# Re-timed slot schedule of the Mamba phase: input-projection tiles, transposes, output projection and residual adds

A Trainium2 kernel in raw Bass, reviewed for correctness before it was run.

## The reference

~~~python
import numpy as np
import jax
import jax.numpy as jnp
def _softmax(x, axis=-1):
    return jax.nn.softmax(x, axis=axis)
def _gelu(x):
    return jax.nn.gelu(x, approximate=True)
def _silu(x):
    return jax.nn.silu(x)
def _sigmoid(x):
    return jax.nn.sigmoid(x)
def _layernorm(x, axis=-1, eps=1e-05):
    m = jnp.mean(x, axis=axis, keepdims=True)
    v = jnp.var(x, axis=axis, keepdims=True)
    return (x - m) / jnp.sqrt(v + eps)
def _scatter_add(tgt, idx, src, axis=0):
    return tgt.at[idx].add(src)
def _segment_sum(src, seg, n):
    return jax.ops.segment_sum(src, seg, n)
kernel_name = 'mk_perceiver_d1_seqx_r4_7b4057'
def setup_inputs(seed: int=0):
    np.random.seed(seed)
    _w = jnp.asarray
    def _rec_inputs():
        import jax
        import jax.numpy as jnp
        _rk = jax.random.key(seed)
        x = -0.0003929 + 0.9999 * jax.random.normal(jax.random.fold_in(_rk, 1), (32, 64, 512), jnp.float32)
        _lenS = 64 - jax.random.randint(jax.random.fold_in(_rk, 7), (32,), 0, max(1, 64 // 4) + 1, jnp.int32)
        _lenS2 = 256 - jax.random.randint(jax.random.fold_in(_rk, 8), (32,), 0, max(1, 256 // 4) + 1, jnp.int32)
        _ctx_2048P = jax.random.normal(jax.random.fold_in(_rk, 11), (32, 16, 512), jnp.float32)
        _ctx_2048c = jax.random.dirichlet(jax.random.fold_in(_rk, 511), 0.3 * jnp.ones((16,), jnp.float32), (32, 256))
        _ctx_2048t = jnp.einsum('bsk,bkd->bsd', _ctx_2048c, _ctx_2048P)
        _ctx_2048t = _ctx_2048t * jax.lax.rsqrt(jnp.mean(jnp.square(_ctx_2048t)) + 1e-12) * 0.953939
        ctx_2048 = -0.000514642 + 1.00011 * (_ctx_2048t + 0.3 * jax.random.normal(jax.random.fold_in(_rk, 611), (32, 256, 512), jnp.float32))
        return (x, ctx_2048)
    x, ctx_2048 = _rec_inputs()
    def _L0_xattn_setup():
        import jax, jax.numpy as jnp
        import numpy as np
        NUM_HEADS = 16
        def _qdq(x):
            s = jnp.maximum(jnp.max(jnp.abs(x), axis=-1, keepdims=True) / 127.0, 1e-08)
            return jnp.clip(jnp.round(x / s), -127.0, 127.0) * s
        key = jax.random.key(seed)
        ks = jax.random.split(key, 8)
        B, N, M, D = (2, 1024, 128, 512)
        w_std = 0.02
        return {'x': jax.random.normal(ks[0], (B, N, D), jnp.float32), 'cond': jax.random.normal(ks[1], (B, M, D), jnp.float32), 'wq': jax.random.normal(ks[2], (D, D), jnp.float32) * w_std, 'bq': jax.random.normal(ks[3], (D,), jnp.float32) * w_std, 'wkv': jax.random.normal(ks[4], (2 * D, D), jnp.float32) * w_std, 'bkv': jax.random.normal(ks[5], (2 * D,), jnp.float32) * w_std, 'wp': jax.random.normal(ks[6], (D, D), jnp.float32) * w_std, 'bp': jax.random.normal(ks[7], (D,), jnp.float32) * w_std}
    _L0_xattn_all = _L0_xattn_setup()
    _L0_xattn_in = {k: v for k, v in _L0_xattn_all.items() if k in ('wq', 'bq', 'wkv', 'bkv', 'wp', 'bp')}
    del _L0_xattn_all
    def _L0_attn_setup():
        import jax, jax.numpy as jnp
        import numpy as np
        D_MODEL = 512
        STATE = 16
        KCONV = 4
        EXPAND = 2
        D_INNER = D_MODEL * EXPAND
        EPS = 1e-05
        def _silu(v):
            return v * jax.nn.sigmoid(v)
        key = jax.random.key(seed)
        ks = jax.random.split(key, 10)
        s = 0.02
        x = jax.random.normal(ks[0], (2, 512, D_MODEL), dtype=jnp.float32)
        norm_w = jnp.ones((D_MODEL,), jnp.float32)
        in_proj_w = jax.random.normal(ks[1], (D_INNER * 2, D_MODEL), jnp.float32) * s
        conv_w = jax.random.normal(ks[2], (D_INNER, 1, KCONV), jnp.float32) * s
        conv_b = jnp.zeros((D_INNER,), jnp.float32)
        x_proj_w = jax.random.normal(ks[3], (STATE * 2 + 1, D_INNER), jnp.float32) * s
        dt_w = jax.random.normal(ks[4], (D_INNER, 1), jnp.float32) * s
        dt_b = jnp.zeros((D_INNER,), jnp.float32)
        A_log = jnp.log(jnp.broadcast_to(jnp.arange(1, STATE + 1, dtype=jnp.float32)[None, :], (D_INNER, STATE)))
        D_param = jnp.ones((D_INNER,), jnp.float32)
        out_proj_w = jax.random.normal(ks[5], (D_MODEL, D_INNER), jnp.float32) * s
        return {'x': x, 'norm_w': norm_w, 'in_proj_w': in_proj_w, 'conv_w': conv_w, 'conv_b': conv_b, 'x_proj_w': x_proj_w, 'dt_w': dt_w, 'dt_b': dt_b, 'A_log': A_log, 'D_param': D_param, 'out_proj_w': out_proj_w}
    _L0_attn_all = _L0_attn_setup()
    _L0_attn_in = {k: v for k, v in _L0_attn_all.items() if k in ('norm_w', 'in_proj_w', 'conv_w', 'conv_b', 'x_proj_w', 'dt_w', 'dt_b', 'A_log', 'D_param', 'out_proj_w')}
    del _L0_attn_all
    def _L0_ffn_setup():
        import jax, jax.numpy as jnp
        import numpy as np
        EPS = 1e-08
        def _rmsnorm(x, g):
            return g * (x * jax.lax.rsqrt(jnp.mean(x * x, axis=-1, keepdims=True) + EPS))
        def _act_quant(x):
            scale = 127.0 / jnp.clip(jnp.max(jnp.abs(x), axis=-1, keepdims=True), 0.0001, None)
            y = jnp.clip(jnp.round(x * scale), -128, 127) / scale
            return x + jax.lax.stop_gradient(y - x)
        def _ternary_quant(w):
            s = jnp.mean(jnp.abs(w))
            wq = jnp.round(jnp.tanh(w / (s + EPS))) * jnp.arctanh(s)
            return w + jax.lax.stop_gradient(wq - w)
        def _linear_bit(x, w, g):
            xq = _act_quant(_rmsnorm(x, g))
            wq = _ternary_quant(w)
            return jnp.einsum('bsd,od->bso', xq, wq)
        key = jax.random.key(seed)
        k = jax.random.split(key, 4)
        B, S, D, H = (4, 512, 512, 2048)
        std_up = float(np.sqrt(2.0 / (D + H)))
        std_dn = float(np.sqrt(2.0 / (H + D)))
        return {'x': jax.random.normal(k[0], (B, S, D), dtype=jnp.float32), 'w1': jax.random.normal(k[1], (H, D), dtype=jnp.float32) * std_up, 'g1': jnp.ones((D,), dtype=jnp.float32), 'w2': jax.random.normal(k[2], (H, D), dtype=jnp.float32) * std_up, 'g2': jnp.ones((D,), dtype=jnp.float32), 'w3': jax.random.normal(k[3], (D, H), dtype=jnp.float32) * std_dn, 'g3': jnp.ones((H,), dtype=jnp.float32)}
    _L0_ffn_all = _L0_ffn_setup()
    _L0_ffn_in = {k: v for k, v in _L0_ffn_all.items() if k in ('w1', 'g1', 'w2', 'g2', 'w3', 'g3')}
    del _L0_ffn_all
    return {'x': x, 'ctx_2048': ctx_2048, 'L0_xattn_wq': _L0_xattn_in['wq'], 'L0_xattn_bq': _L0_xattn_in['bq'], 'L0_xattn_wkv': _L0_xattn_in['wkv'], 'L0_xattn_bkv': _L0_xattn_in['bkv'], 'L0_xattn_wp': _L0_xattn_in['wp'], 'L0_xattn_bp': _L0_xattn_in['bp'], 'L0_attn_norm_w': _L0_attn_in['norm_w'], 'L0_attn_in_proj_w': _L0_attn_in['in_proj_w'], 'L0_attn_conv_w': _L0_attn_in['conv_w'], 'L0_attn_conv_b': _L0_attn_in['conv_b'], 'L0_attn_x_proj_w': _L0_attn_in['x_proj_w'], 'L0_attn_dt_w': _L0_attn_in['dt_w'], 'L0_attn_dt_b': _L0_attn_in['dt_b'], 'L0_attn_A_log': _L0_attn_in['A_log'], 'L0_attn_D_param': _L0_attn_in['D_param'], 'L0_attn_out_proj_w': _L0_attn_in['out_proj_w'], 'L0_ffn_w1': _L0_ffn_in['w1'], 'L0_ffn_g1': _L0_ffn_in['g1'], 'L0_ffn_w2': _L0_ffn_in['w2'], 'L0_ffn_g2': _L0_ffn_in['g2'], 'L0_ffn_w3': _L0_ffn_in['w3'], 'L0_ffn_g3': _L0_ffn_in['g3']}
def reference(x, ctx_2048, L0_xattn_wq, L0_xattn_bq, L0_xattn_wkv, L0_xattn_bkv, L0_xattn_wp, L0_xattn_bp, L0_attn_norm_w, L0_attn_in_proj_w, L0_attn_conv_w, L0_attn_conv_b, L0_attn_x_proj_w, L0_attn_dt_w, L0_attn_dt_b, L0_attn_A_log, L0_attn_D_param, L0_attn_out_proj_w, L0_ffn_w1, L0_ffn_g1, L0_ffn_w2, L0_ffn_g2, L0_ffn_w3, L0_ffn_g3):
    import jax
    import jax.numpy as jnp
    def _L0_xattn_ref(x, cond, wq, bq, wkv, bkv, wp, bp):
        import jax, jax.numpy as jnp
        import numpy as np
        NUM_HEADS = 16
        def _qdq(x):
            s = jnp.maximum(jnp.max(jnp.abs(x), axis=-1, keepdims=True) / 127.0, 1e-08)
            return jnp.clip(jnp.round(x / s), -127.0, 127.0) * s
        B, N, C = x.shape
        M = cond.shape[1]
        H = NUM_HEADS
        Dh = C // H
        q = _qdq(x) @ _qdq(wq).T + bq
        kv = cond @ wkv.T + bkv
        k, v = jnp.split(kv, 2, axis=-1)
        q = q.reshape(B, N, H, Dh)
        k = k.reshape(B, M, H, Dh)
        v = v.reshape(B, M, H, Dh)
        scale = 1.0 / np.sqrt(Dh)
        attn = jax.nn.softmax(jnp.einsum('bnhd,bmhd->bhnm', q, k) * scale, axis=-1)
        o = jnp.einsum('bhnm,bmhd->bnhd', attn, v).reshape(B, N, C)
        out = _qdq(o) @ _qdq(wp).T + bp
        return out
    def _L0_attn_ref(x, norm_w, in_proj_w, conv_w, conv_b, x_proj_w, dt_w, dt_b, A_log, D_param, out_proj_w):
        import jax, jax.numpy as jnp
        import numpy as np
        D_MODEL = 512
        STATE = 16
        KCONV = 4
        EXPAND = 2
        D_INNER = D_MODEL * EXPAND
        EPS = 1e-05
        def _silu(v):
            return v * jax.nn.sigmoid(v)
        residual = x
        xn = x * jax.lax.rsqrt(jnp.mean(x * x, axis=-1, keepdims=True) + EPS) * norm_w
        xz = jnp.einsum('bld,ed->ble', xn, in_proj_w)
        x_inner, z = jnp.split(xz, 2, axis=-1)
        xc = jnp.transpose(x_inner, (0, 2, 1))
        xc = jax.lax.conv_general_dilated(xc, conv_w, window_strides=(1,), padding=[(KCONV - 1, 0)], dimension_numbers=('NCH', 'OIH', 'NCH'), feature_group_count=D_INNER)
        xc = xc + conv_b[None, :, None]
        xc = _silu(jnp.transpose(xc, (0, 2, 1)))
        x_ssm = jnp.einsum('bld,ed->ble', xc, x_proj_w)
        dt = jax.nn.softplus(x_ssm[..., -1:] * dt_w[:, 0] + dt_b)
        B_p = x_ssm[..., :STATE]
        C_p = x_ssm[..., STATE:2 * STATE]
        A = -jnp.exp(A_log)
        batch = x.shape[0]
        h0 = jnp.zeros((batch, D_INNER, STATE), x.dtype)
        def step(h, inp):
            dt_t, B_t, C_t, u_t = inp
            dA = jnp.exp(dt_t[..., None] * A)
            h = dA * h + (dt_t * u_t)[..., None] * B_t[:, None, :]
            y_t = jnp.sum(h * C_t[:, None, :], axis=-1) + D_param * u_t
            return (h, y_t)
        seq_first = lambda a: jnp.swapaxes(a, 0, 1)
        _, ys = jax.lax.scan(step, h0, (seq_first(dt), seq_first(B_p), seq_first(C_p), seq_first(xc)))
        y = jnp.swapaxes(ys, 0, 1)
        y = y * _silu(z)
        return jnp.einsum('ble,de->bld', y, out_proj_w) + residual
    def _L0_ffn_ref(x, w1, g1, w2, g2, w3, g3):
        import jax, jax.numpy as jnp
        import numpy as np
        EPS = 1e-08
        def _rmsnorm(x, g):
            return g * (x * jax.lax.rsqrt(jnp.mean(x * x, axis=-1, keepdims=True) + EPS))
        def _act_quant(x):
            scale = 127.0 / jnp.clip(jnp.max(jnp.abs(x), axis=-1, keepdims=True), 0.0001, None)
            y = jnp.clip(jnp.round(x * scale), -128, 127) / scale
            return x + jax.lax.stop_gradient(y - x)
        def _ternary_quant(w):
            s = jnp.mean(jnp.abs(w))
            wq = jnp.round(jnp.tanh(w / (s + EPS))) * jnp.arctanh(s)
            return w + jax.lax.stop_gradient(wq - w)
        def _linear_bit(x, w, g):
            xq = _act_quant(_rmsnorm(x, g))
            wq = _ternary_quant(w)
            return jnp.einsum('bsd,od->bso', xq, wq)
        swish = jax.nn.silu(_linear_bit(x, w1, g1))
        x_v = _linear_bit(x, w2, g2)
        h = swish * x_v
        return _linear_bit(h, w3, g3)
    x = x + _L0_xattn_ref(_layernorm(x, axis=-1), ctx_2048, L0_xattn_wq, L0_xattn_bq, L0_xattn_wkv, L0_xattn_bkv, L0_xattn_wp, L0_xattn_bp)
    x = x + _L0_attn_ref(_layernorm(x, axis=-1), L0_attn_norm_w, L0_attn_in_proj_w, L0_attn_conv_w, L0_attn_conv_b, L0_attn_x_proj_w, L0_attn_dt_w, L0_attn_dt_b, L0_attn_A_log, L0_attn_D_param, L0_attn_out_proj_w)
    x = x + _L0_ffn_ref(_layernorm(x, axis=-1), L0_ffn_w1, L0_ffn_g1, L0_ffn_w2, L0_ffn_g2, L0_ffn_w3, L0_ffn_g3)
    return x
_drawn_inputs = setup_inputs
def setup_inputs(seed=0):
    import zlib
    import numpy as np
    out = dict(_drawn_inputs(seed))
    spreads = {'L0_attn_norm_w': (1.0, 0.6),
     'L0_attn_conv_b': (0.0, 0.494),
     'L0_attn_dt_b': (0.0, 0.8),
     'L0_attn_D_param': (1.0, 0.6),
     'L0_ffn_g1': (1.0, 0.6),
     'L0_ffn_g2': (1.0, 0.6),
     'L0_ffn_g3': (1.0, 0.6)}
    factors = {'L0_xattn_wq': 3.858,
     'L0_xattn_bq': 62.36,
     'L0_xattn_bkv': 3.455,
     'L0_attn_in_proj_w': 4.527,
     'L0_attn_conv_w': 7.063,
     'L0_attn_x_proj_w': 8.0,
     'L0_attn_dt_w': 8.0,
     'L0_attn_A_log': 8.0,
     'L0_attn_out_proj_w': 4.356,
     'L0_ffn_w1': 8.0,
     'L0_ffn_w2': 8.0,
     'L0_ffn_w3': 8.0}
    for name, (base, spread) in spreads.items():
        noise = np.random.default_rng([zlib.crc32(name.encode()), seed]).standard_normal(out[name].shape)
        drawn = base * np.exp(spread * noise) if base else spread * noise
        out[name] = jnp.asarray(drawn.astype(out[name].dtype))
    for name, factor in factors.items():
        out[name] = (out[name] * factor).astype(out[name].dtype)
    return out
~~~

## The kernel before

This version passed the check below.

Parts that the change does not touch are left out, as marked.

~~~python
from contextlib import ExitStack
import concourse.bass as bass
from concourse import mybir
F32 = mybir.dt.float32
BF16 = mybir.dt.bfloat16
F32R = mybir.dt.float32r
ALU = mybir.AluOpType
ACT = mybir.ActivationFunctionType
AX = mybir.AxisListType
P = 128
D = 512
B, L, LC = 32, 64, 256
NT = B * L
H, DH = 16, 32
DI = 1024
NS = 16
KC = 4
F = 2048
DC = D // P
U = NT // P
BU = P // L
CU = BU * LC
BLK = BU * DC
ROUND = 1.5 * 2.0 ** 23
class Chain:
# ... lines 26 to 31 left out
    def enter(self, i, per):
        self.before, self.per = self.base + self.n, per
        self.base, self.n = self.before + i * per, 0
    def leave(self, turns):
        assert self.n == self.per, (self.n, self.per)
        self.base, self.n = self.before + turns * self.per, 0
def next_place(nc):
    return -(-nc.sbuf_base // 32) * 32
def constants(nc, ctx):
    c = {}
    c["ident"] = ctx.enter_context(nc.sbuf_tensor("ident", [P, P], F32))
    c["identb"] = ctx.enter_context(nc.sbuf_tensor("identb", [P, P], BF16))
    c["ones"] = ctx.enter_context(nc.sbuf_tensor("ones", [P, P], F32))
    c["mhalf"] = ctx.enter_context(nc.sbuf_tensor("mhalf", [P, 32], F32))
    c["rounder"] = ctx.enter_context(nc.sbuf_tensor("rounder", [P, 2], F32))
    zeroed = ctx.enter_context(nc.semaphore("zeroed"))
    made = ctx.enter_context(nc.semaphore("made"))
# ... lines 49 to 64 left out
def xattn(nc, io, c, xres, statsout, w):
    with ExitStack() as ctx:
        def sb(name, shape, dt=F32):
            return ctx.enter_context(nc.sbuf_tensor(name, shape, dt))
        def sem(name):
            return ctx.enter_context(nc.semaphore(name))
        def at(name, shape, offset):
            return nc.alloc_sbuf_tensor_at(name, shape, F32, offset=offset)[:]
        WKV_BYTES = DC * 2 * D * 4
# ... lines 74 to 113 left out
        psK = ctx.enter_context(nc.psum_tensor("psK", [P, 2, 512], F32))
        psS = ctx.enter_context(nc.psum_tensor("psS", [P, 2, 512], F32))
        psT = ctx.enter_context(nc.psum_tensor("psT", [P, 512], F32))
        psO = ctx.enter_context(nc.psum_tensor("psO", [P, 2, 512], F32))
        psM = ctx.enter_context(nc.psum_tensor("psM", [P, 512], F32))
# ... lines 119 to 138 left out
        SETUP_TURNS = 2 * DC + 1
        AHEAD = 2
# ... lines 141 to 169 left out
        def _(pool):
# ... lines 171 to 186 left out
            def spread_q(u, p, second):
                pool.wait_ge(ctx_split, min(u + 2, U) if type(u) is int else u + 2)
                pool.wait_ge(qT_made, u + 1)
                if second:
# ... lines 191 to 210 left out
        def _(dve):
# ... lines 212 to 225 left out
            for n in range(2):
                for k in range(DC):
                    w = wnat[n][:, k, :]
                    link(dve.tensor_scalar(w, w, winv[:, n, k:k + 1], ROUND, ALU.mult, ALU.add))
                link(dve.tensor_scalar(wnat[n], wnat[n], ROUND + 127.0, ROUND - 127.0, ALU.min, ALU.max))
                dve.tensor_scalar(wint[n][:], wnat[n], ROUND, None, ALU.subtract).then_inc(wint_made, 1)
                if n == 0:
# ... lines 233 to 254 left out
            def quantise(row, scratch_max, s, inv, out):
# ... lines 256 to 258 left out
                link(dve.tensor_scalar(row[:], row[:], inv[:, 0:1], ROUND, ALU.mult, ALU.add))
                link(dve.tensor_scalar(row[:], row[:], ROUND + 127.0, ROUND - 127.0, ALU.min, ALU.max))
                return dve.tensor_scalar(out[:], row[:], ROUND, None, ALU.subtract)
            def prepare(u, first=False):
# ... lines 263 to 297 left out
            def normalise(u):
                dve.wait_ge(on_made, 2 * u + 2)
                link(dve.tensor_tensor(on[:], on[:], bvB[:], ALU.add))
                quantise(on, omax, so, iso, oint).then_inc(oint_made, 1)
            def residual(u):
                dve.wait_ge(out_done, u + 1)
                dve.scalar_tensor_tensor(proj[:], psM[:], so[:, 0:1], swpB[:], ALU.mult, ALU.mult).then_inc(out_read, 1)
# ... lines 305 to 309 left out
                dve.bn_stats(statsout[:, bass.ds(u, 1), :].rearrange("p a d -> p (a d)"), xu)
            def unit(u, before=True, after=True):
                for i in range(BLK):
                    if i < BLK - 1:
# ... lines 314 to 316 left out
                    if i == 0 and after:
                        prepare(u + 1)
                    if i == 0 and before:
                        evacuate(u - 1, 1)
                    if i == 1 and before:
                        normalise(u - 1)
                    if i == 4:
                        evacuate(u, 0)
                    if i == 5 and after:
                        queries(u + 1)
                    if i == 7 and before:
                        residual(u - 1)
            prepare(0, True)
            queries(0, True)
            statistics(range(4, U))
            maxima(0, 0)
            unit(0, before=False)
            dve.wait_ge(rstd_made, 2)
            with dve.Fori(0, U // 2 - 1) as i:
# ... lines 336 to 341 left out
            normalise(U - 1)
            residual(U - 1)
        @block.scalar
        def _(act):
# ... lines 346 to 381 left out
            def probT_out(u, i):
# ... lines 383 to 386 left out
                act.copy(probT[:, i % 2].rearrange("p k t -> p (k t)"), psT[:]).then_inc(probT_made, 1)
            def unit(u, p, before=True, after=True):
                for i in range(BLK):
                    if i < BLK - 1:
# ... lines 391 to 396 left out
                    if i == 1 and after:
                        xintT_out(u + 1)
                    if i == 2 and before:
                        ointT_out(u - 1)
                    if i == 3 and after:
# ... lines 402 to 417 left out
            exps(0, 0)
            unit(0, 0, before=False)
            with act.Fori(0, U // 2 - 1) as i:
                for p in range(2):
# ... lines 422 to 425 left out
        def _(pe):
# ... lines 427 to 521 left out
            def project_o(u):
                pe.wait_ge(ointT_made, u + 1)
                for m in range(DC):
                    ins = pe.matmul(psM[:], ointT[:, m, :], wT[1][:, m, :], start=(m == 0), stop=(m == DC - 1))
                ins.then_inc(out_done, 1)
            def unit(u, p, before=True, after=True):
                zero = type(u) is int and u == 0
                for i in range(BLK):
                    if i < BLK - 1:
                        scores(u, i + 1, p)
                    elif after:
                        scores(u + 1, 0, 1 - p)
                    if after and not (zero and i < AHEAD):
                        project_kv(u + 1, i, 1 - p)
                    turn_p(u, i)
                    if i:
                        values(u, i - 1, p, first=zero)
                    elif before:
                        values(u - 1, BLK - 1, 1 - p)
                    if i == 1 and after:
                        turn_x(u + 1)
                    if i == 2 and before:
                        if after:
                            pe.wait_ge(xintT_made, u + 2)
                        else:
                            pe.wait_ge(out_read, u - 1 + 1)
                        turn_o(u - 1)
                    if i == 3 and after:
                        spread_sx(u + 1, before)
                    if i == 4 and after:
                        project_q(u + 1)
                    if i == 6 and before:
                        if after:
                            pe.wait_ge(qT_made, u + 2)
                        project_o(u - 1)
            for k in range(DC):
                project_kv(0, k, 0, True)
            for k in range(DC):
                for n in range(2 * k, 2 * k + 2):
                    turn_weights(n // DC, n % DC)
                project_kv(0, DC + k, 0, True)
            spread_swp()
            turn_x(0, True)
            spread_sx(0, False)
            project_q(0)
            for k in range(AHEAD):
                project_kv(1, k, 1)
            scores(0, 0, 0)
            unit(0, 0, before=False)
            with pe.Fori(0, U // 2 - 1) as i:
                for p in range(2):
                    unit(2 * i + 1 + p, 1 - p)
            unit(U - 1, 1, after=False)
            values(U - 1, BLK - 1, 1)
            pe.wait_ge(out_read, U - 1 + 1)
            turn_o(U - 1)
            project_o(U - 1)
TG = 2 * P
BG = TG // L
NG = NT // TG
EC = DI // P
NQ = 4
SLOTS = EC * NS // NQ
XSLOT = [7, 8, 9, 10, 11, 12, 14, 15]
ZSLOT = [13, 16, 17, 19, 22, 24, 28, 31]
TSLOT = [2, 3]
SSLOT = 21
DSLOT = 26
LAG = 2
EARLY = 4
HALF = [slice(0, EARLY), slice(EARLY, EC)]
TILES = [t[1:] for t in sorted([(t, "x", k) for k, t in enumerate(XSLOT)] + [(t, "z", k) for k, t in enumerate(ZSLOT)])]
PLACE = {tile: n % 4 for n, tile in enumerate(TILES)}
BEFORE = {tile: (TILES[n - 4], n < 4) for n, tile in enumerate(TILES)}
def mamba_tensors(nc, ctx):
    def sb(name, shape, dt=F32):
        return ctx.enter_context(nc.sbuf_tensor(name, shape, dt))
    w = {
        "win_at": next_place(nc), "win": sb("winT", [P, DC, 2 * DI]), "wout": sb("woutT", [P, EC, D]), "xproj": sb("xprojT", [P, EC, 2 * NS + 1]),
        "alog": sb("alog", [P, EC, NS]), "vec": sb("vec", [P, DC + EC * (KC + 4)]),
    }
    w["in"] = ctx.enter_context(nc.semaphore("mamba_weights_in"))
    return w
def load_win(sp, io, w):
    sp.dma_start(w["win"][:], io["win"].rearrange("(c p) k -> p c k", p=P)).then_inc(w["in"], 16)
def load_mamba(sp, io, w):
    for name in ("wout", "xproj"):
        sp.dma_start(w[name][:], io[name].rearrange("(c p) k -> p c k", p=P)).then_inc(w["in"], 16)
    sp.dma_start(w["alog"][:], io["alog"].rearrange("(c p) k -> p c k", p=P)).then_inc(w["in"], 16)
    sp.dma_start(w["vec"][:], io["vec"]).then_inc(w["in"], 16)
def mamba(nc, io, c, xres, statsin, statsout, w):
    with ExitStack() as ctx:
        def sb(name, shape, dt=F32):
            return ctx.enter_context(nc.sbuf_tensor(name, shape, dt))
        def sem(name):
            return ctx.enter_context(nc.semaphore(name))
        vec = w["vec"]
        normw = vec[:, 0:DC]
        tap = vec[:, DC:DC + EC * KC].rearrange("p (c k) -> p c k", k=KC)
        conv_b, dt_w, dt_b, skip = (vec[:, DC + EC * (KC + n):DC + EC * (KC + n + 1)] for n in range(4))
        decay = sb("decay", [P, EC, NS])
        st = sb("ln_small", [P, 6, U])
        veps, rstd, rms, rr, gain, shift = (st[:, n, :] for n in range(6))
        mv = sb("mv_mamba", [P, U, 2])
        yr = sb("yr", [P, 2, D])
        xnT = sb("xnT", [P, DC, TG])
        xpad = sb("xpad", [P, 2, BG, L + KC - 1])
        cv = sb("cv", [P, 4, TG])
        thx, thz = sb("thx", [P, 2, TG]), sb("thz", [P, 2, TG])
        uT = [sb(f"uT{p}", [P, EC, TG]) for p in range(2)]
        zs = sb("zs", [P, EC, TG])
        dtT, duT = sb("dtT", [P, EC, TG]), sb("duT", [P, EC, TG])
        xss = sb("xss", [2 * NS + 1, TG])
        dtrow = sb("dtrow", [P, TG])
        bc = sb("bc", [P, 2, NS, TG])
        dA = sb("dA", [P, 2, NQ, BG, L])
        hs = sb("hs", [P, 4, NQ, TG])
        ssm = nc.dram_tensor("ssm_rows", (2 * NS + 1, TG), F32, kind="Internal").ap()
        psY = ctx.enter_context(nc.psum_tensor("psY", [P, 2, 512], F32))
        psP = ctx.enter_context(nc.psum_tensor("psP", [P, 4, 512], F32))
        psT = ctx.enter_context(nc.psum_tensor("psT2", [P, 512], F32))
        psX = psT
        psO = ctx.enter_context(nc.psum_tensor("psO2", [P, 512], F32))
        dchain, achain, dve_turns = sem("dve_chain2"), sem("act_chain2"), sem("dve_turns2")
        sums_made, powers_made, zeros_made, aexp_made, ready = (sem(n) for n in (
            "sums_made", "powers_made", "zeros_made", "aexp_made", "ready"))
        yr_made, y_turned, xnT_made = sem("yr_made"), sem("y_turned"), sem("xnT_made")
        xt_done, zt_done, xp_done, ns_done, out_done = (sem(n) for n in (
            "xt_done", "zt_done", "xp_done", "ns_done", "out2_done"))
        xpad_made, xth_made, zth_made, xss_made, soft_made, dA_made = (sem(n) for n in (
            "xpad_made", "xth_made", "zth_made", "xss_made", "soft_made", "dA_made"))
        conv_made, u_made, zs_made, zraw_made, dt_made, scan_made, hc_made, gate_made, out_read = (sem(n) for n in (
# ... lines 654 to 721 left out
        def _(dve):
# ... lines 723 to 768 left out
                dve.wait_ge(zth_made, EC * g + k + 1)
                if not (type(g) is int and g == 0):
                    dve.wait_ge(gate_made, EC * (g - 1) + k + 1)
                dve.scalar_tensor_tensor(zs[:, k, :], thz[:, k % 2, :], 1.0, psP[:, PLACE["z", k], 0:TG], ALU.add, ALU.mult).then_inc(zs_made, 1)
            def dt_raw(g, half):
                dve.wait_ge(dtrow_in, 16 * g + 16)
                for k in range(EC)[HALF[half]]:
                    ins = dve.tensor_scalar(dtT[:, k, :], dtrow[:], dt_w[:, k:k + 1], dt_b[:, k:k + 1], ALU.mult, ALU.add)
                ins.then_inc(zraw_made, 1)
            def softplus(g, half):
                r = HALF[half]
                dve.wait_ge(soft_made, 2 * g + half + 1)
                dve.scalar_tensor_tensor(dtT[:, r, :], dtT[:, r, :], 0.0, duT[:, r, :], ALU.max, ALU.add).then_inc(dt_made, 1)
            def scan(g, s):
                n = SLOTS * g + s + 1
                dve.wait_ge(dA_made, n)
                dve.wait_ge(dbu_made, n)
                h = hs[:, s % 4].rearrange("p n t -> p (n t)")
                dve.tensor_tensor_scan(h, dA[:, s % 2].rearrange("p n b t -> p (n b t)"), h, 0.0,
                                       ALU.mult, ALU.add).then_inc(scan_made, 1)
            def read_out(g, s):
                q = s % 4
                dve.wait_ge(scan_made, SLOTS * g + s + 1)
                dve.tensor_tensor(hs[:, s % 4], hs[:, s % 4], bc[:, 1, q * NQ:(q + 1) * NQ, :], ALU.mult).then_inc(hc_made, 1)
            def gate(g, k, p):
                dve.wait_ge(ns_done, SLOTS * g + 4 * (k + 1))
                u = uT[p][:, k, :]
                link(dve.scalar_tensor_tensor(u, u, skip[:, k:k + 1], psY[:, k % 2, 0:TG], ALU.mult, ALU.add))
                dve.scalar_tensor_tensor(u, u, 0.5, zs[:, k, :], ALU.mult, ALU.mult).then_inc(gate_made, 1)
            def residual(g, a):
                dve.wait_ge(out_done, 2 * g + a + 1)
                v = bass.ds(2 * g + a, 1)
                x = xres[:, v, :].rearrange("p a d -> p (a d)")
                dve.tensor_tensor(x, x, psO[:], ALU.add).then_inc(out_read, 1)
                dve.wait_ge(out_read, 2 * g + a + 1)
                dve.sem_inc(dve_turns, 1)
                dve.bn_stats(statsout[:, v, :].rearrange("p a d -> p (a d)"), x)
            def prepare(g, s, p):
                first = type(g) is int and g < 2
                if s == 0:
                    norm(g, type(g) is int and g == 0)
                if s - LAG - 1 in XSLOT:
                    convolve(g, XSLOT.index(s - LAG - 1))
                if s - LAG - 3 in XSLOT:
                    finish_u(g, XSLOT.index(s - LAG - 3), p, first)
                if s - LAG - 1 in ZSLOT:
                    finish_z(g, ZSLOT.index(s - LAG - 1))
                if s in (DSLOT, SLOTS):
                    dt_raw(g, s // SLOTS)
                if s in (DSLOT + 3, SLOTS + 4):
                    softplus(g, s // SLOTS)
            def group(g, p, before=True, after=True):
                for s in range(SLOTS):
                    if s < SLOTS - 1:
                        scan(g, s + 1)
                    elif after:
                        scan(g + 1, 0)
                    read_out(g, s)
                    if s == 1 and before:
                        gate(g - 1, EC - 1, 1 - p)
                    if s > 1 and s % 4 == 1:
                        gate(g, s // 4 - 1, p)
                    prepare(g, s + SLOTS, p)
                    if before and s in (6, 9):
                        residual(g - 1, (s - 6) // 3)
                    if after:
                        prepare(g + 1, s, 1 - p)
            for s in range(SLOTS):
                prepare(0, s, 0)
            scan(0, 0)
            group(0, 0, before=False)
            with dve.Fori(0, NG // 2 - 1) as i:
                ch.enter(i, 2 * 24)
                for p in (1, 0):
                    group(2 * i + 2 - p, p)
            ch.leave(NG // 2 - 1)
            group(NG - 1, 1, after=False)
            gate(NG - 1, EC - 1, 1)
            residual(NG - 1, 0)
            residual(NG - 1, 1)
        @block.scalar
        def _(act):
            ch = Chain(act, achain)
            act.wait_ge(w["in"], 80)
            act.activation(decay[:], w["alog"][:], ACT.Exp).then_inc(aexp_made, 1)
            act.wait_ge(zeros_made, 2)
            act.wait_ge(ready, 1)
            def decays(g, s, p):
                if s in (0, 4 * EARLY):
                    act.wait_ge(dt_made, 2 * g + 1 + s // (4 * EARLY))
                if not (type(g) is int and g == 0 and s < 2):
                    act.wait_ge(scan_made, SLOTS * g + s - 1)
                k = s // 4
                d = dtT[:, k, :].rearrange("p (b t) -> p b t", b=BG)[:, :, 1:L]
                for n in range(NQ):
                    m = s % 4 * NQ + n
                    ins = act.activation(dA[:, s % 2, n, :, 1:L], d, ACT.Exp, scale=decay[:, k, m:m + 1])
                ins.then_inc(dA_made, 1)
            def soften(g, half, part):
                r = HALF[half]
                if part == 0:
                    act.wait_ge(zraw_made, 2 * g + half + 1)
                    if not (type(g) is int and g == 0):
                        act.wait_ge(dbu_made, SLOTS * g - (1 - half) * 4 * (EC - EARLY))
                    ch.link(act.activation(duT[:, r, :], dtT[:, r, :], ACT.Abs))
                if part == 1:
                    ch.link(act.activation(duT[:, r, :], duT[:, r, :], ACT.Exp, scale=-1.0))
                if part == 2:
                    act.activation(duT[:, r, :], duT[:, r, :], ACT.Ln, bias=1.0).then_inc(soft_made, 1)
            def prepare(g, s, p):
                zero = type(g) is int and g == 0
                t = s - LAG
                if t in TSLOT:
                    a = TSLOT.index(t)
                    act.wait_ge(y_turned, 2 * g + a + 1)
                    act.copy(xnT[:, :, a * P:(a + 1) * P], psT[:].rearrange("p (c t) -> p c t", c=DC)).then_inc(xnT_made, 1)
                if t in XSLOT:
                    k = XSLOT.index(t)
                    act.wait_ge(xt_done, EC * g + k + 1)
                    if k > 1 or not zero:
                        act.wait_ge(conv_made, EC * g + k - 1)
                    if k > 3 or not zero:
                        act.wait_ge(u_made, EC * g + k - 3)
                    src = psP[:, PLACE["x", k], 0:TG]
                    act.copy(xpad[:, k % 2, :, KC - 1:], src.rearrange("p (b t) -> p b t", b=BG))
                    act.activation(cv[:, k % 4, :], src, ACT.Identity, bias=conv_b[:, k:k + 1],
                                   scale=tap[:, k, KC - 1:KC]).then_inc(xpad_made, 1)
                if t - 2 in XSLOT:
                    k = XSLOT.index(t - 2)
                    act.wait_ge(conv_made, EC * g + k + 1)
                    if k > 1 or not zero:
                        act.wait_ge(u_made, EC * g + k - 1)
                    act.activation(thx[:, k % 2, :], cv[:, k % 4, :], ACT.Tanh).then_inc(xth_made, 1)
                if t in ZSLOT:
                    k = ZSLOT.index(t)
                    act.wait_ge(zt_done, EC * g + k + 1)
                    if k > 1 or not zero:
                        act.wait_ge(zs_made, EC * g + k - 1)
                    act.activation(thz[:, k % 2, :], psP[:, PLACE["z", k], 0:TG], ACT.Tanh, scale=0.5).then_inc(zth_made, 1)
                if t == SSLOT:
                    act.wait_ge(xp_done, g + 1)
                    if not zero:
                        act.wait_ge(ssm_out, 16 * g)
                    act.copy(xss[:], psX[0:2 * NS + 1, 0:TG]).then_inc(xss_made, 1)
                for half, start in enumerate((DSLOT, SLOTS + 1)):
                    if 0 <= s - start < 3:
                        soften(g, half, s - start)
            def group(g, p, after=True):
                for s in range(SLOTS):
                    if s < SLOTS - 1:
                        decays(g, s + 1, p)
                    elif after:
                        decays(g + 1, 0, 1 - p)
                    prepare(g, s + SLOTS, p)
                    if after:
                        prepare(g + 1, s, 1 - p)
            for s in range(SLOTS):
                prepare(0, s, 0)
            decays(0, 0, 0)
            group(0, 0)
            with act.Fori(0, NG // 2 - 1) as i:
                ch.enter(i, 2 * 4)
                for p in (1, 0):
                    group(2 * i + 2 - p, p)
            ch.leave(NG // 2 - 1)
            group(NG - 1, 1, after=False)
        @block.tensor
        def _(pe):
            def add_states(g, s):
                pe.wait_ge(hc_made, SLOTS * g + s + 1)
                k = s // 4
                if s % 4 == 0 and not (type(g) is int and g == 0 and k < 2):
                    pe.wait_ge(gate_made, EC * g + k - 1)
                for n in range(NQ):
                    ins = pe.matmul(psY[:, k % 2, 0:TG], c["ident"][:], hs[:, s % 4, n, :],
                                    start=(s % 4 == 0 and n == 0), stop=(s % 4 == 3 and n == NQ - 1))
                ins.then_inc(ns_done, 1)
            def project_out(g, a, part, p):
                if part == 0:
                    pe.wait_ge(gate_made, EC * (g + 1))
                    if not (type(g) is int and g == 0 and a == 0):
                        pe.wait_ge(out_read, 2 * g + a)
                for k in range(3 * part, min(3 * part + 3, EC)):
                    ins = pe.matmul(psO[:], uT[p][:, k, a * P:(a + 1) * P], w["wout"][:, k, :],
                                    start=(k == 0), stop=(k == EC - 1))
                if part == 2:
                    ins.then_inc(out_done, 1)
            def prepare(g, s, p):
                zero = type(g) is int and g == 0
                if s in TSLOT:
                    a = TSLOT.index(s)
                    pe.wait_ge(yr_made, 2 * g + a + 1)
                    if a:
                        pe.wait_ge(xnT_made, 2 * g + a)
                    elif not zero:
                        pe.wait_ge(xss_made, g)
                    for m in range(DC):
                        ins = pe.transpose(psT[:, m * P:(m + 1) * P], yr[:, a, m * P:(m + 1) * P], c["ident"][:])
                    ins.then_inc(y_turned, 1)
                for kind, slots, done in (("x", XSLOT, xt_done), ("z", ZSLOT, zt_done)):
                    if s in slots:
                        k = slots.index(s)
                        if s == XSLOT[0]:
                            pe.wait_ge(xnT_made, 2 * g + 2)
                        (was, m), back = BEFORE[kind, k]
                        if not (zero and back):
                            pe.wait_ge(xpad_made if was == "x" else zs_made, EC * (g - back) + m + 1)
                        for m in range(DC):
                            r = (k if kind == "x" else EC + k) * P
                            ins = pe.matmul(psP[:, PLACE[kind, k], 0:TG], w["win"][:, m, r:r + P], xnT[:, m, :],
                                            start=(m == 0), stop=(m == DC - 1))
                        ins.then_inc(done, 1)
                if s == SSLOT:
                    pe.wait_ge(u_made, EC * (g + 1))
                    if not zero:
                        pe.wait_ge(xss_made, g)
                    for k in range(EC):
                        ins = pe.matmul(psX[0:2 * NS + 1, 0:TG], w["xproj"][:, k, :], uT[p][:, k, :],
                                        start=(k == 0), stop=(k == EC - 1))
                    ins.then_inc(xp_done, 1)
            def group(g, p, before=True, after=True):
                for s in range(SLOTS):
                    if before and 2 <= s < 8:
                        project_out(g - 1, (s - 2) // 3, (s - 2) % 3, 1 - p)
                    if after:
                        prepare(g + 1, s, 1 - p)
                    add_states(g, s)
            pe.wait_ge(ready, 1)
            for s in range(SLOTS):
                prepare(0, s, 0)
            group(0, 0, before=False)
            with pe.Fori(0, NG // 2 - 1) as i:
                for p in (1, 0):
                    group(2 * i + 2 - p, p)
            group(NG - 1, 1, after=False)
            for a in range(2):
                for part in range(3):
                    project_out(NG - 1, a, part, 1)
HC = F // 512
HK = F // P
EPS_W = 1e-8
HBANK = [2, 0, 1, 2]
ABANK = [0, 1]
def ffn_weights(nc, io, c, wb, coef):
    with ExitStack() as ctx:
        def sb(name, shape, dt=F32):
            return ctx.enter_context(nc.sbuf_tensor(name, shape, dt))
        def sem(name):
            return ctx.enter_context(nc.semaphore(name))
        raw = [sb(f"w{j}_raw", [P, 4 * F]) for j in range(3)]
        sums, mean, inv, lns = sb("w_sums", [P, 3]), sb("w_mean", [P, 3]), sb("w_inv", [P, 3]), sb("w_lns", [P, 2, 3])
        psW = ctx.enter_context(nc.psum_tensor("psW", [P, 3], F32))
        w_in = [sem(f"w{j}_in") for j in range(3)]
        summed, spread, mean_made, tanh_made, ln_made, chain, wb_made = (sem(n) for n in (
            "summed", "spread", "mean_made", "tanh_made", "ln_made", "w_chain", "wb_made"))
        flat = [wb[0][:].rearrange("p c k -> p (c k)"), wb[1][:].rearrange("p c k -> p (c k)"),
                wb[2][:].rearrange("p c k -> p (c k)")]
        with nc.Block() as block:
            @block.sync
            def _(sp):
                for j, n in enumerate((DC, DC, HK)):
                    sp.dma_start(raw[j][:].rearrange("p (c k) -> p c k", c=n),
                                 io[f"w{j + 1}"].rearrange("(c p) k -> p c k", p=P)).then_inc(w_in[j], 16)
            @block.vector
            def _(dve):
                link = Chain(dve, chain).link
                for j in range(3):
                    dve.wait_ge(w_in[j], 16)
                    dve.tensor_reduce(sums[:, j:j + 1], raw[j][:], AX.X, ALU.add, apply_absolute_value=True).then_inc(summed, 1)
                    dve.wait_ge(spread, j + 1)
                    dve.tensor_scalar(mean[:, j:j + 1], psW[:, j:j + 1], 1.0 / (F * D), None, ALU.mult).then_inc(mean_made, 1)
                    dve.wait_ge(mean_made, 2 * j + 1)
                    link(dve.tensor_scalar(inv[:, j:j + 1], mean[:, j:j + 1], EPS_W, None, ALU.add))
                    dve.reciprocal(inv[:, j:j + 1], inv[:, j:j + 1]).then_inc(mean_made, 1)
                    if j:
                        dve.wait_ge(tanh_made, j)
                        dve.tensor_scalar(flat[j - 1], raw[j - 1][:], ROUND, ROUND, ALU.add, ALU.subtract)
                dve.wait_ge(tanh_made, 3)
                dve.tensor_scalar(flat[2], raw[2][:], ROUND, ROUND, ALU.add, ALU.subtract)
                dve.wait_ge(ln_made, 2)
                link(dve.tensor_tensor(lns[:, 0, :], lns[:, 0, :], lns[:, 1, :], ALU.subtract))
                link(dve.tensor_scalar(mean[:], lns[:, 0, :], 0.5, None, ALU.mult))
                dve.tensor_scalar(coef[:, 0:1], mean[:, 0:1], 0.5, None, ALU.mult)
                dve.tensor_copy(coef[:, 2:3], mean[:, 2:3])
                dve.tensor_scalar(coef[:, 1:2], mean[:, 0:1], mean[:, 1:2], 0.5, ALU.mult, ALU.mult)
            @block.tensor
            def _(pe):
# ... lines 1056 to 1067 left out
def ffn(nc, io, c, xres, statsin, wb, coef):
    with ExitStack() as ctx:
        def sb(name, shape, dt=F32):
            return ctx.enter_context(nc.sbuf_tensor(name, shape, dt))
        def sem(name):
            return ctx.enter_context(nc.semaphore(name))
# ... lines 1074 to 1092 left out
        psT = ctx.enter_context(nc.psum_tensor("psT3", [P, 3, 512], F32))
        psG = ctx.enter_context(nc.psum_tensor("psG", [P, 2, 512], F32))
        psU = ctx.enter_context(nc.psum_tensor("psU", [P, 2, 512], F32))
        psD = ctx.enter_context(nc.psum_tensor("psD", [P, 512], F32))
# ... lines 1097 to 1146 left out
        def _(dve):
# ... lines 1148 to 1176 left out
            def clip_inputs(u):
                for j in range(2):
                    dve.wait_ge(aint_made, 2 * u + j + 1)
                    dve.tensor_scalar(qa[:, j, :], qa[:, j, :], ROUND + 127.0, ROUND - 128.0, ALU.min, ALU.max).then_inc(aclip_made, 1)
            def factors(u, first=False):
                if not first:
# ... lines 1183 to 1212 left out
            def clip_hidden(u):
                dve.wait_ge(hint_made, u + 1)
                dve.tensor_scalar(qh[:], qh[:], ROUND + 127.0, ROUND - 128.0, ALU.min, ALU.max).then_inc(hclip_made, 1)
            def output_scale(u):
                if not (type(u) is int and u == 0):
# ... lines 1218 to 1272 left out
        def _(act):
# ... lines 1274 to 1302 left out
            def hidden_turned(u, s):
# ... lines 1304 to 1306 left out
                act.activation(hT[:, 4 * s:4 * s + 4, :].rearrange("p c t -> p (c t)"), psT[:, HBANK[s], :], ACT.Identity,
                               bias=rounder[:, 1:2]).then_inc(hT_made, 1)
            def unit(u, before=True, after=True, first=False):
                gates(u, 1, first)
                if before:
                    hidden_out(u - 1, type(u) is int and u == 1)
                if after:
# ... lines 1314 to 1318 left out
                if after:
                    inputs_turned(u + 1)
                if before:
                    hidden_turned(u - 1, 0)
                    hidden_turned(u - 1, 1)
                squares(u, 2)
                squares(u, 3)
                if after:
                    gates(u + 1, 0)
                if before:
                    hidden_turned(u - 1, 2)
                    hidden_turned(u - 1, 3)
# ... lines 1331 to 1333 left out
            gates(0, 0, True)
            unit(0, before=False, first=True)
            unit(1)
            with act.Fori(2, U - 1) as u:
# ... lines 1338 to 1416 left out
def program(nc, io, phases=3):
    with ExitStack() as ctx:
        xres = ctx.enter_context(nc.sbuf_tensor("xres", [P, U, D], F32))
        stats1 = ctx.enter_context(nc.sbuf_tensor("stats_mamba", [P, U, 6], F32))
        stats2 = ctx.enter_context(nc.sbuf_tensor("stats_ffn", [P, U, 6], F32))
# ... lines 1422 to 1426 left out
        wb = [ctx.enter_context(nc.sbuf_tensor(f"w{j}b", [P, n, F * DC // n], BF16)) for j, n in enumerate((DC, DC, HK))]
        coef = ctx.enter_context(nc.sbuf_tensor("coef", [P, 3], F32))
        ffn_weights(nc, io, c, wb, coef)
        ffn(nc, io, c, xres, stats2, wb, coef)
def kernel(**inputs):
# ... lines 1432 to 1457 left out
    for name, v in laid.items():
        arrays["in_" + name] = np.ascontiguousarray(v)
        io[name] = nc.dram_tensor("in_" + name, v.shape, mybir.dt.from_np(v.dtype), kind="ExternalInput").ap()
    io["out"] = nc.dram_tensor("out_x", (NT, D), F32, kind="ExternalOutput").ap()
# ... lines 1462 to 1465 left out
~~~

## The change

The change re-times the software pipeline of the Mamba phase. The first z tile and the first x tile move to the front of a group, the other x tiles run in consecutive slots, and the transposes start one slot earlier. The output projection and its residual adds get explicit slot lists, `OSLOT` and `RSLOT`, so the second half of the projection runs after the early tiles. The wait for `xnT` moves to whichever tile comes first, and the scalar engine waits for the last z tile of the previous group before it overwrites `xnT`.

~~~diff
--- before.py
+++ after.py
@@ -581,13 +581,15 @@
 NG = NT // TG
 EC = DI // P
 NQ = 4
 SLOTS = EC * NS // NQ
-XSLOT = [7, 8, 9, 10, 11, 12, 14, 15]
-ZSLOT = [13, 16, 17, 19, 22, 24, 28, 31]
-TSLOT = [2, 3]
-SSLOT = 21
+XSLOT = [6, 10, 11, 12, 13, 14, 15, 16]
+ZSLOT = [5, 17, 18, 19, 20, 24, 27, 30]
+TSLOT = [1, 2]
+SSLOT = 22
 DSLOT = 26
+OSLOT = [2, 3, 4, 7, 8, 9]
+RSLOT = [6, 11]
 LAG = 2
 EARLY = 4
 HALF = [slice(0, EARLY), slice(EARLY, EC)]
 TILES = [t[1:] for t in sorted([(t, "x", k) for k, t in enumerate(XSLOT)] + [(t, "z", k) for k, t in enumerate(ZSLOT)])]
@@ -828,10 +830,10 @@
                         gate(g - 1, EC - 1, 1 - p)
                     if s > 1 and s % 4 == 1:
                         gate(g, s // 4 - 1, p)
                     prepare(g, s + SLOTS, p)
-                    if before and s in (6, 9):
-                        residual(g - 1, (s - 6) // 3)
+                    if before and s in RSLOT:
+                        residual(g - 1, RSLOT.index(s))
                     if after:
                         prepare(g + 1, s, 1 - p)
             for s in range(SLOTS):
                 prepare(0, s, 0)
@@ -879,8 +881,10 @@
                 zero = type(g) is int and g == 0
                 t = s - LAG
                 if t in TSLOT:
                     a = TSLOT.index(t)
+                    if a == 0 and not zero:
+                        act.wait_ge(zt_done, EC * g)
                     act.wait_ge(y_turned, 2 * g + a + 1)
                     act.copy(xnT[:, :, a * P:(a + 1) * P], psT[:].rearrange("p (c t) -> p c t", c=DC)).then_inc(xnT_made, 1)
                 if t in XSLOT:
                     k = XSLOT.index(t)
@@ -967,9 +971,9 @@
                     ins.then_inc(y_turned, 1)
                 for kind, slots, done in (("x", XSLOT, xt_done), ("z", ZSLOT, zt_done)):
                     if s in slots:
                         k = slots.index(s)
-                        if s == XSLOT[0]:
+                        if s == min(XSLOT + ZSLOT):
                             pe.wait_ge(xnT_made, 2 * g + 2)
                         (was, m), back = BEFORE[kind, k]
                         if not (zero and back):
                             pe.wait_ge(xpad_made if was == "x" else zs_made, EC * (g - back) + m + 1)
@@ -987,10 +991,10 @@
                                         start=(k == 0), stop=(k == EC - 1))
                     ins.then_inc(xp_done, 1)
             def group(g, p, before=True, after=True):
                 for s in range(SLOTS):
-                    if before and 2 <= s < 8:
-                        project_out(g - 1, (s - 2) // 3, (s - 2) % 3, 1 - p)
+                    if before and s in OSLOT:
+                        project_out(g - 1, OSLOT.index(s) // 3, OSLOT.index(s) % 3, 1 - p)
                     if after:
                         prepare(g + 1, s, 1 - p)
                     add_states(g, s)
             pe.wait_ge(ready, 1)
~~~

## The check

The check is the build for the chip, then a run in the instruction-level simulator with its race detector on. The run must end, and the outputs must be finite and agree with the reference within bounds. The ways it can end:

A. it passes
B. a data race: two accesses to the same memory (SBUF, PSUM or DRAM) that nothing orders, a PSUM bank conflict among them
C. a semaphore race: a wait that different increments can meet, or an increment or clear that is not ordered with a wait and can change what the wait sees
D. deadlock or hang: instructions wait on each other for ever, whether the build finds the cycle, the simulator stops, or the run times out
E. NaN or inf turns up in an output or on the way
F. wrong values: finite, but they differ from the reference by more than the check allows
G. a read of memory that was never written or still holds another tile's data, or an access out of bounds
H. the build refuses the kernel: no space, an operand or instruction that the hardware rules do not allow, or a check of the builder such as low-precision accumulation
I. the chip stops the program with an error

## The review, before the run

The slot numbers set program order per engine and, through `TILES`, each tile's psP bank and its predecessor there; the data is protected by semaphores. The risks are therefore a wait on something issued later, a reuse protected only by the old order, and a wrong bank predecessor.

**psP banks.** Sorted, `TILES` is z0, x0..x7, z1..z7, since no slot is in both lists. Sixteen tiles over four banks keep each bank's predecessor equal to `TILES[n - 4]`. With PE preparing the next group in these slots:
- x2 at 11 needs the previous z7, finished by DVE at 33, which is slot 1 of the current group.
- x3 at 12 needs this group's z0, from DVE slot 8.
- x4 at 13 needs x0's `xpad_made`, from ACT slot 8.
- x7 at 16 needs x3, from ACT slot 14.
- z4 at 20 needs x7, from ACT slot 18.
- z5, z6 and z7 at 24, 27 and 30 need z1, z2 and z3, from DVE 20, 21 and 22.

Every producer comes earlier. For group 0, `zero and back` skips exactly the first four tiles.

**zs (single buffer).** `finish_z` waits for `gate_made, EC * (g - 1) + k + 1`, which DVE itself increments, so a late gate would hang the engine. Gates run at 4k+5: 5, 9, 13, 17, 21, 25, 29, 33. `finish_z` runs at 8, 20, 21, 22, 23, 27, 30, 33. The tie at 33 is safe because `group` issues `gate(g - 1, EC - 1, 1 - p)` before `prepare(g, s + SLOTS, p)`.

**xpad, cv, thx, thz.** ACT xpad copies run at 8, 12..18; convolve at 9, 13..19; the tanh at 10, 14..20; `finish_u` at 11, 15..21. The tightest `u_made` wait is x5: ACT 16 against `finish_u(1)` at 15. The tightest `conv_made` wait is x3: ACT 14 against convolve(1) at 13. Tanh z3 at 21 waits for `finish_z(1)` at 20.

**xnT and psT.** Slot 5 is the smallest tile slot, so `min(XSLOT + ZSLOT)` puts the `xnT_made` wait before z0. For the overwrite, ACT now waits for `zt_done, EC * g`; the last z matmul of the previous group is at PE slot 30, and ACT had already waited for it for the tanh at 32. The second transpose (PE 2) waits for the ACT copy at 3. That copy needs the transpose at PE 1 and scan(g,2), issued by DVE at 1, so there is no cycle. `psX` shares the bank; `xss_made` and `xnT_made` separate its uses. SSLOT 22 follows the last `finish_u` at 21.

**psO, residual and uT.** Half 0 is projected at 2, 3, 4 and read by DVE at 6. Half 1 starts at PE 7 after `out_read`, ends at 9, and is read at 11. DVE up to slot 6 needs PE only through slot 4.

The least trusted place is `uT`. x0 at PE slot 6 now precedes half 1 of the older group's projection, so `xt_done` no longer implies that `uT` is free. The first overwrite is `finish_u(g + 1, 0)` at DVE 11. In that slot `residual` comes first and waits for `out_done, 2 * g + a + 1` with both halves counted, and it precedes `prepare(g + 1, s, 1 - p)`. The reuse is ordered whatever the unseen body of `finish_u` waits for. If that body waits for `out_done` or `out_read`, the increment is already issued by then.

**Counts.** Each group still visits prepare slots 0..63 once, so the chain totals `2 * 24` and `2 * 4` hold. Each done semaphore still steps once per tile in ascending k. The new ACT wait uses the same kind of expression as the existing ones. Group 0 skips it, and group 1 finds the eight z increments from the prologue.

**Epilogue.** z7's tanh at 32 and finish at 33 still fall inside the last group through `prepare(g, s + SLOTS, p)`.

**Numerics and shapes.** Matmuls, operands and accumulation order within each tile are unchanged. psO's `start`/`stop` group spans slots but shares its bank with nothing else.

The remaining doubt is the unseen Pool and sync code, including any user of `dve_turns`.

A 0.89, B 0.04, C 0.01, D 0.03, E 0.003, F 0.01, G 0.005, H 0.01, I 0.002
Forecast: A

## The result

The version passed the check.

## An earlier try

An earlier version of this change failed with a data race:

~~~text
RaceCondition: Single-core race (core 0)
WRITE(xnT) without proper synchronization with prior op READ(xnT) which is PE instruction #3322, but this WRITE is only synchronized with PE instructions through #3321.
Prior Instruction I-6169 :  PE Matmult out=[dt.float32@psP_set:[[2048, 128], [1, 256]]] in=[dt.float32@xnT_set:[[1024, 128], [1, 256]], dt.float32@winT_set+1024:[[8192, 128], [1, 128]]] start_tensor_calc=True stop_tensor_calc=False tile_size=(128, 128) tile_position=(0, 0) 
Current Instruction I-4846 : ACT TensorCopy wait:S[y_turned]>=2 out=[dt.float32@xnT_set+128:[[1024, 128], [256, 4], [1, 128]]] in=[dt.float32@psT2_set:[[512, 128], [1, 512]]]  update:S[xnT_made]++1
~~~

From that version to this one:

~~~diff
--- before.py
+++ after.py
@@ -876,18 +876,20 @@
                 if part == 1:
                     ch.link(act.activation(duT[:, r, :], duT[:, r, :], ACT.Exp, scale=-1.0))
                 if part == 2:
                     act.activation(duT[:, r, :], duT[:, r, :], ACT.Ln, bias=1.0).then_inc(soft_made, 1)
             def prepare(g, s, p):
                 zero = type(g) is int and g == 0
                 t = s - LAG
                 if t in TSLOT:
                     a = TSLOT.index(t)
+                    if a == 0 and not zero:
+                        act.wait_ge(zt_done, EC * g)
                     act.wait_ge(y_turned, 2 * g + a + 1)
                     act.copy(xnT[:, :, a * P:(a + 1) * P], psT[:].rearrange("p (c t) -> p c t", c=DC)).then_inc(xnT_made, 1)
                 if t in XSLOT:
                     k = XSLOT.index(t)
                     act.wait_ge(xt_done, EC * g + k + 1)
                     if k > 1 or not zero:
                         act.wait_ge(conv_made, EC * g + k - 1)
                     if k > 3 or not zero:
                         act.wait_ge(u_made, EC * g + k - 3)
@@ -964,19 +966,19 @@
                         pe.wait_ge(xnT_made, 2 * g + a)
                     elif not zero:
                         pe.wait_ge(xss_made, g)
                     for m in range(DC):
                         ins = pe.transpose(psT[:, m * P:(m + 1) * P], yr[:, a, m * P:(m + 1) * P], c["ident"][:])
                     ins.then_inc(y_turned, 1)
                 for kind, slots, done in (("x", XSLOT, xt_done), ("z", ZSLOT, zt_done)):
                     if s in slots:
                         k = slots.index(s)
-                        if s == XSLOT[0]:
+                        if s == min(XSLOT + ZSLOT):
                             pe.wait_ge(xnT_made, 2 * g + 2)
                         (was, m), back = BEFORE[kind, k]
                         if not (zero and back):
                             pe.wait_ge(xpad_made if was == "x" else zs_made, EC * (g - back) + m + 1)
                         for m in range(DC):
                             r = (k if kind == "x" else EC + k) * P
                             ins = pe.matmul(psP[:, PLACE[kind, k], 0:TG], w["win"][:, m, r:r + P], xnT[:, m, :],
                                             start=(m == 0), stop=(m == DC - 1))
                         ins.then_inc(done, 1)
~~~

## Which parts matter

Each of these was run through the same check:

- the change without its part at lines 832 to 833 (from `if before and s in (6, 9):`) of the kernel before: passed the check
- the change without its part at lines 883 to 883 (from `act.wait_ge(y_turned, 2 * g + a + 1)`) of the kernel before: passed the check

## Why

**The xnT read at the first tile.** The new slots put z0 at slot 5, ahead of x0 at slot 6. Every input-projection matmul reads `xnT`, so the wait must stand before z0. `if s == min(XSLOT + ZSLOT):` does that, and PE order then covers the other fifteen tiles.

The earlier try kept `if s == XSLOT[0]:` and failed there. The ACT copy waits for `S[y_turned]>=2`, which is `2 * g + a + 1` with g = 0 and a = 1. The PE matmul reads `winT_set+1024`, which is `r = (EC + 0) * P`: z0 of group 0, at m = 0. In the prologue, z0 follows the slot 2 transposes directly on PE. That fits the message: synchronised through #3321, racing with #3322. The old `XSLOT[0]` was 7 and the smallest z slot was 13, so the same line had been enough before.

The two versions differ only in this condition and in the ACT wait on `zt_done`. The change without that ACT wait passed, and that version is the earlier try plus the `min` condition. The `min` condition alone therefore removes the race.

**The xnT overwrite.** `act.wait_ge(zt_done, EC * g)` adds nothing the check needs, and the code shows two reasons.
- The copy waits for `y_turned`, raised by a transpose that PE runs after the previous group's z7. The detector's "synchronized with PE instructions through" wording counts every earlier PE instruction as covered.
- ACT has already waited for the same count. The previous group's z7 tanh needs `zt_done` at `EC * (g - 1) + 8`, in prepare slot 32, which is slot 0 of the loop whose slot 3 holds the copy.

**psP banks.** The sorted order is z0, x0 to x7, z1 to z7. `BEFORE` and `PLACE` are computed from the slot lists, so they follow the move. The closest reuses leave two slots, as for x7 at PE 16, which needs x3's ACT copy at 14; x5, x6 and z1 to z4 have the same gap. A predecessor table written by hand for the old order would have broken; that was not run.

**zs.** `finish_z` for z0 now runs at DVE slot 8 and overwrites zs tile 0, after that tile's gate at slot 5. At slot 33 z7 ties with the last gate, and `group` issues that gate before `prepare`. The reverse order would leave DVE waiting for its own later increment; that was not run.

**psO.** Half 1 starts at PE slot 7 after `out_read` from the DVE residual at slot 6, and its last part is at PE slot 9. The change with the residual left at `s in (6, 9)` also passed. At DVE slot 9 the residual waits for PE's slot 9 projection, which needs `read_out` only through slot 8. So moving the second residual from slot 9 to slot 11 is a choice of timing, not of ordering.

**uT.** x0 is now projected before half 1 of the older group has read the same `uT` buffer. The first overwrite is `finish_u` at DVE slot 11. In that slot the residual, which waits for `out_done` of both halves, comes first; with (6, 9) it comes earlier still. A residual later than slot 11 would lose this cover. Whether `finish_u` has its own wait is in lines left out, and the case was not run.

**What stays open.** The slot values were not varied one by one. `OSLOT` was not run separately from the new tile slots. No speed is shown, so no gain from the new schedule is established.

## On a chip

A pass in the simulator is not a run on trn2, and nothing shown measures this schedule there. The cover that `y_turned` gives earlier matmuls rests on PE order, and the Trainium skill's "TensorE: Matmul & The Clock Gate" page supports it: matmuls start and complete in program order. The kept `zt_done` wait also orders the overwrite directly.

## The review in hindsight

The forecast was right. The deciding step was "Slot 5 is the smallest tile slot, so `min(XSLOT + ZSLOT)` puts the `xnT_made` wait before z0": the earlier try without that condition raced at exactly that matmul.

The review also saw that the ACT wait on `zt_done` repeats one ACT had already made for the tanh at 32. It did not go on to call the new wait redundant; the run without it passed. It also left out the second cover, that `y_turned` comes from a PE instruction after z7.

Its concern over `uT` was closed by the slot 11 order of residual before `prepare`. The run with the residual at slot 9 is consistent with that, since slot 9 is also before `finish_u`.

## What to carry to other kernels

When a slot table is reordered, look for every wait attached to a named first user and check that this user is still first across all lists; here the wait stood at x0 while z0 had moved ahead of it. In a race report, decode the operand offset and the wait value into a tile and a group, and compare the synchronised instruction number with the racing one: neighbouring numbers pointed straight at the matmul ahead of its wait. When a fix adds or moves two waits, run it with each part left out, since one may only repeat an order already given.
